# A change to a kernel

A Trainium2 kernel in raw Bass. Each change is traced through the code before it is run; then its result is given, and at the end why.

## The inputs

From the reference program:

~~~python
kernel_name = 'mk_gnn_resnorm_d1_gnn_r32_f2cac2'
_drawn_inputs = setup_inputs
def setup_inputs(seed: int=0):
    np.random.seed(seed)
    _w = jnp.asarray
    def _rec_inputs():
        import jax
        import jax.numpy as jnp
        _gk = jax.random.key(seed)
        x = -0.000202 + 1 * jax.random.normal(jax.random.fold_in(_gk, 1), (50000, 256), jnp.float32)
        src = jax.random.randint(jax.random.fold_in(_gk, 2), (50000,), 0, 50000, jnp.int32)
        dst = jnp.minimum((50000 * jax.random.uniform(jax.random.fold_in(_gk, 3), (50000,)) ** 2.0).astype(jnp.int32), 49999)
        _o = jnp.argsort(dst, stable=True)
        src = src[_o]
        dst = dst[_o]
        edge_attr_64 = -5.3897e-05 + 0.999841 * jax.random.normal(jax.random.fold_in(_gk, 12), (50000, 64), jnp.float32)
        edge_weight1 = jax.random.uniform(jax.random.fold_in(_gk, 13), (50000, 1), jnp.float32, 0.0, 0.999998)
        return (x, src, dst, edge_attr_64, edge_weight1)
    x, src, dst, edge_attr_64, edge_weight1 = _rec_inputs()
    def _L0_gnn_setup():
        import jax, jax.numpy as jnp
        import numpy as np
        LOG2 = float(np.log(2.0))
        def ssp(x):
            return jax.nn.softplus(x) - LOG2
        N_ATOMS, N_EDGES, N_HF, N_RBF = (25000, 12500, 256, 64)
        key = jax.random.key(seed)
        ks = jax.random.split(key, 16)
        s = 1.0 / np.sqrt(N_HF)
        sr = 1.0 / np.sqrt(N_RBF)
        return {'x': jax.random.normal(ks[0], (N_ATOMS, N_HF), jnp.float32), 'rbf': jax.random.normal(ks[1], (N_EDGES, N_RBF), jnp.float32), 'dist_cut': jax.random.uniform(ks[2], (N_EDGES, 1), jnp.float32), 'idx_i': jax.random.randint(ks[3], (N_EDGES,), 0, N_ATOMS), 'idx_j': jax.random.randint(ks[4], (N_EDGES,), 0, N_ATOMS), 'W_in2f': jax.random.normal(ks[5], (N_HF, N_HF), jnp.float32) * s, 'Wf1': jax.random.normal(ks[6], (N_RBF, N_HF), jnp.float32) * sr, 'bf1': jnp.zeros((N_HF,), jnp.float32), 'Wf2': jax.random.normal(ks[7], (N_HF, N_HF), jnp.float32) * s, 'bf2': jnp.zeros((N_HF,), jnp.float32), 'Wo1': jax.random.normal(ks[8], (N_HF, N_HF), jnp.float32) * s, 'bo1': jnp.zeros((N_HF,), jnp.float32), 'Wo2': jax.random.normal(ks[9], (N_HF, N_HF), jnp.float32) * s, 'bo2': jnp.zeros((N_HF,), jnp.float32)}
    _L0_gnn_all = _L0_gnn_setup()
    _L0_gnn_in = {k: v for k, v in _L0_gnn_all.items() if k in ('W_in2f', 'Wf1', 'bf1', 'Wf2', 'bf2', 'Wo1', 'bo1', 'Wo2', 'bo2')}
    del _L0_gnn_all
    return {'x': x, 'src': src, 'dst': dst, 'edge_attr_64': edge_attr_64, 'edge_weight1': edge_weight1, 'L0_gnn_W_in2f': _L0_gnn_in['W_in2f'], 'L0_gnn_Wf1': _L0_gnn_in['Wf1'], 'L0_gnn_bf1': _L0_gnn_in['bf1'], 'L0_gnn_Wf2': _L0_gnn_in['Wf2'], 'L0_gnn_bf2': _L0_gnn_in['bf2'], 'L0_gnn_Wo1': _L0_gnn_in['Wo1'], 'L0_gnn_bo1': _L0_gnn_in['bo1'], 'L0_gnn_Wo2': _L0_gnn_in['Wo2'], 'L0_gnn_bo2': _L0_gnn_in['bo2']}
def setup_inputs(seed=0):
    import zlib
    import numpy as np
    out = dict(_drawn_inputs(seed))
    spreads = {'L0_gnn_bf1': (0.0, 0.8),
     'L0_gnn_bf2': (0.0, 0.509),
     'L0_gnn_bo1': (0.0, 0.336),
     'L0_gnn_bo2': (0.0, 0.1)}
    factors = {}
    for name, (base, spread) in spreads.items():
        noise = np.random.default_rng([zlib.crc32(name.encode()), seed]).standard_normal(out[name].shape)
        drawn = base * np.exp(spread * noise) if base else spread * noise
        out[name] = jnp.asarray(drawn.astype(out[name].dtype))
    for name, factor in factors.items():
        out[name] = (out[name] * factor).astype(out[name].dtype)
    return out
~~~

## The kernel

This version passes the check below. Parts that the changes do not touch are left out, as marked.

~~~python
from contextlib import ExitStack
import concourse.bass as bass
from concourse import mybir
ALU = mybir.AluOpType
ACT = mybir.ActivationFunctionType
F32 = mybir.dt.float32
F32R = mybir.dt.float32r
# ... lines 8 to 15 stand in the diff
        self.n, self.par, self.nth, self.rows = number, parity, nth, rows
        self.p = rows // R
def wait(eng, sem, value):
    if isinstance(value, int) and value <= 0:
        return
    eng.wait_ge(sem, value)
def build(nc, t, out):
    N, D = t["x"].shape
    E = t["src"].shape[0]
    A = t["edge_attr_64"].shape[1]
    H = D // P
    ROWS = R * P
    assert D == 2 * P and 2 * A == P and E == N and E % R == 0
# ... lines 29 to 32 left out
    def run(eng, *stages):
        lags = [lag for _, lag in stages]
        first = max(lags) + 2
        first += (G - 1 - first) % 2
        rounds = (G - 1 - first) // 2
        def straight(steps):
            for s in steps:
                for stage, lag in stages:
                    if 0 <= s - lag < G:
                        stage(group(s - lag))
        straight(range(first))
        with eng.Fori(0, rounds) as i:
            for u in range(2):
                for stage, lag in stages:
                    k = first + u - lag
                    stage(Group(i * 2 + k, k % 2, i + (k // 2 + 1), ROWS))
        straight(range(first + 2 * rounds, G + max(lags)))
    acc = nc.dram_tensor("acc", [N + P, D], F32, kind="Internal").ap()
    with ExitStack() as ctx:
        def sb(name, shape, dt=F32):
            return ctx.enter_context(nc.sbuf_tensor(name, shape, dt))
        def sem(name):
            return ctx.enter_context(nc.semaphore(name))
        bank = [ctx.enter_context(nc.psum_tensor(f"bank{i}", [P, 512], F32)) for i in range(8)]
        ident = sb("ident", [P, P])
        below = sb("below", [P, P])
        ones = sb("ones", [2, P])
        ones_r = sb("ones_r", [2, P], F32R)
        w_in, wf2, wo1, wo2 = (sb(n, [P, H, D]) for n in ("w_in", "wf2", "wo1", "wo2"))
        w_in_h, w_in_l, wf2_h, wf2_l, wo1_h, wo1_l = (
            sb(n, [P, H, D], F32R) for n in ("w_in_h", "w_in_l", "wf2_h", "wf2_l", "wo1_h", "wo1_l"))
# ... lines 64 to 74 stand in the diff
        spare_i = sb("spare_i", [P, 1], I32)
        spare_f = sb("spare_f", [P, 1])
        to_spare = sb("to_spare", [P, R, G])
        half = sb("half", [P, 1])
        neg_half = sb("neg_half", [P, R])
        CLEAR = 10
        zeros = sb("zeros", [P, CLEAR * D])
        attr = sb("attr", [P, 2, R, 2, A])
        srcb = sb("srcb", [P, 2, ROWS], I32)
# ... lines 84 to 101 stand in the diff
        ssp2 = sb("ssp2", [P, 2, H, R, P])
        squares = msg
        total, neg_mean, square, veps, rstd = (sb(n, [P, 2, R]) for n in ("total", "neg_mean", "square", "veps", "rstd"))
        dve_own = sem("dve_own")
        const_in = sem("const_in")
        rows_in = sem("rows_in")
        rows_zero = sem("rows_zero")
        zeros_made = sem("zeros_made")
        rows_cast = sem("rows_cast")
        made = sem("made")
# ... lines 112 to 117 stand in the diff
        xg_in = [[sem(f"xg_in{u}{r}") for r in range(R)] for u in range(2)]
        added = sem("added")
        dst_ready = sem("dst_ready")
        src_ready = sem("src_ready")
        same_ready = sem("same_ready")
        earlier_ready, move_ready = sem("earlier_ready"), sem("move_ready")
        xt_ps = sem("xt_ps")
        xh_sb, xl_sb = sem("xh_sb"), sem("xl_sb")
# ... lines 126 to 145 stand in the diff
        veps_sb = sem("veps_sb")
# ... lines 147 to 153 stand in the diff
            return ap[bass.ds(g.n * ROWS, g.rows)]
        def col(table, r, g):
            return table[0:g.p, r, bass.ds(g.n, 1)]
        @block.sync
        def _(sp):
            sp.wait_ge(rows_zero, 1)
            flat = t["edge_weight1"].rearrange("e a -> (e a)")
            for dest, ap in ((rows_i[:, 0], t["src"]), (rows_i[:, 1], t["dst"]), (rows_f[:, 2], flat)):
                sp.dma_start(dest[0:G - 1, :], ap[0:(G - 1) * ROWS].rearrange("(g e) -> g e", e=ROWS)).then_inc(rows_in, 16)
                sp.dma_start(dest[G - 1:G, 0:TAIL], ap[(G - 1) * ROWS:E].rearrange("(g e) -> g e", e=TAIL)).then_inc(rows_in, 16)
            for k in range(2):
# ... lines 165 to 175 stand in the diff
                for k in range(2):
                    sp.dma_start(attr[0:g.p, g.par, :, k, :], rows_of(t["edge_attr_64"], g).rearrange("(p r) a -> p r a", r=R)).then_inc(attr_in[g.par], 16)
                wait(sp, same_ready, (g.n - 1) * R)
                sp.sem_inc(sp_step, 1)
                sp.dma_start(srcb[:, g.par, 0:g.rows], rows_of(t["src"], g).partition_broadcast(P)).then_inc(srcb_in[g.par], 16)
            run(sp, (load, 0))
            sp.wait_ge(added, 16 * R * G)
            def fetch_m(g):
                wait(sp, mt_ps, (g.n - 1) * H)
                sp.sem_inc(sp_step, 1)
                sp.dma_start(m_in[0:g.p, g.par].rearrange("p r d -> p (r d)"), rows_of(acc, g).rearrange("(p r) d -> p (r d)", r=R)).then_inc(m_got[g.par], 16)
            def fetch_x(g):
                wait(sp, res_sb, g.n - 1)
                sp.sem_inc(sp_step, 1)
                sp.dma_start(x_in[0:g.p, g.par].rearrange("p r d -> p (r d)"), rows_of(t["x"], g).rearrange("(p r) d -> p (r d)", r=R)).then_inc(x_got[g.par], 16)
            def store(g):
                wait(sp, norm_sb, g.n + 1)
                sp.sem_inc(sp_step, 1)
                sp.dma_start(rows_of(out, g).rearrange("(p r) d -> p (r d)", r=R), normed[0:g.p, g.par].rearrange("p r d -> p (r d)")).then_inc(stored[g.par], 16)
            run(sp, (fetch_m, 0), (fetch_x, 1), (store, 5))
            for u in range(2):
                sp.wait_ge(stored[u], 16 * len(range(u, G, 2)))
        @block.gpsimd
        def _(pool):
            pool.memset(ident[:], 0.0).then_inc(pool_step, 1)
# ... lines 201 to 206 left out
            pool.affine_select(out=ident[:], in_=ident[:], compare_op=ALU.not_equal, fill=1.0, base=0,
# ... lines 208 to 211 left out
            def gather(r):
                def stage(g):
                    wait(pool, dst_ready, g.n + 1)
                    wait(pool, xt_ps, (g.n - 1) * 2)
                    pool.sem_inc(pool_step, 1)
                    pool.indirect_dma_start(xg[g.par][r][0:g.p, :], None, t["x"],
                                            bass.IndirectOffsetOnAxis(ap=dst_ix[g.par][r][0:g.p, :], axis=0)).then_inc(xg_in[g.par][r], 16)
                return stage
            def scatter(r):
                def stage(g):
                    if isinstance(g.n, int) and g.n == 0 and r == 0:
                        pool.wait_ge(cleared, 16 * (CLEARS + 1))
                    wait(pool, src_ready, g.n + 1)
                    wait(pool, y_sb, g.n * 2 + r // 2 + 1)
                    wait(pool, added, (g.n * R + r) * 16)
                    pool.sem_inc(pool_step, 1)
                    pool.indirect_dma_start(acc, bass.IndirectOffsetOnAxis(ap=src_ix[g.par][r][0:g.p, :], axis=0),
                                            y[0:g.p, g.par, r], None, compute_op=ALU.add).then_inc(added, 16)
                return stage
            run(pool, (gather(0), 0), (gather(1), 0), (scatter(2), 4), (gather(2), 0), (scatter(3), 4), (gather(3), 0),
                (scatter(0), 3), (scatter(1), 3))
            def norm(g):
# ... lines 234 to 238 left out
                pool.sem_inc(pool_step, 1)
                for r in range(R):
                    last = pool.tensor_scalar(normed[0:g.p, g.par, r], res[0:g.p, g.par, r], neg_mean[0:g.p, g.par, r:r + 1],
                                              rstd[0:g.p, g.par, r:r + 1], ALU.add, ALU.mult)
                last.then_inc(norm_sb, 1)
            run(pool, (norm, 0))
        @block.tensor
        def _(pe):
            pe.wait_ge(made, 6)
            pe.wait_ge(rows_cast, 1)
            for k in range(3):
                if k == 2:
                    pe.wait_ge(rows_in, 16 * 6)
# ... lines 252 to 262 stand in the diff
                    for k in range(2):
                        pe.wait_ge(xg_in[g.par][2 * q + k], g.nth * 16)
                    wait(pe, xl_sb, (g.n - 1) * 2 + q + 1)
                    for h in range(H):
                        for k in range(2):
                            c = (h * 2 + k) * P
                            last = pe.transpose(bank[q][:, c:c + g.p], xg[g.par][2 * q + k][0:g.p, h * P:(h + 1) * P], ident[0:g.p, 0:g.p])
# ... lines 270 to 335 stand in the diff
                for h in range(H):
                    for r in range(R):
                        last = pe.transpose(bank[2 * g.par + h][:, r * P:r * P + g.p], m_in[0:g.p, g.par, r, h * P:(h + 1) * P], ident[0:g.p, 0:g.p])
                    last.then_inc(mt_ps, 1)
            def out2(g):
                pe.wait_ge(ssp2_sb, g.n * H + H)
                wait(pe, res_sb, g.n - 1)
                for q in range(2):
                    for k in range(2):
# ... lines 345 to 351 stand in the diff
        def _(act):
            act.preload_act_table_set("natural_log_exp_and_others")
            act.wait_ge(zeros_made, 1)
            act.wait_ge(rows_in, 16 * 6)
            act.wait_ge(const_in, 16 * CONSTS)
            for c in range(CLEARS):
                act.dma_start(acc[c * CLEAR * P:(c + 1) * CLEAR * P, :].rearrange("(p k) d -> p (k d)", k=CLEAR), zeros[:]).then_inc(cleared, 16)
            rest = N + P - CLEARS * CLEAR * P
            act.dma_start(acc[CLEARS * CLEAR * P:N + P, :].rearrange("(p k) d -> p (k d)", k=2), zeros[0:rest // 2, 0:2 * D]).then_inc(cleared, 16)
            def high(out_, in_, done):
                act.activation(out_, in_, ACT.Copy).then_inc(done, 1)
# ... lines 363 to 410 stand in the diff
                    act.wait_ge(y_ps, g.n * 2 + q + 1)
                    wait(act, added, ((g.n - 1) * R + 2 * q - 2) * 16)
# ... lines 413 to 424 stand in the diff
                    act.activation(lnz[:, h], expz[:, h], ACT.Ln, bias=half[:], scale=0.5).then_inc(ln2, 1)
            def deviation(g):
# ... lines 427 to 433 stand in the diff
        @block.vector
        def _(dve):
            dve.memset(rows_i[:], 0).then_inc(dve_own, 1)
            dve.memset(rows_f[:, 2], 0.0).then_inc(dve_own, 1)
            dve.wait_ge(dve_own, 2)
            dve.sem_inc(rows_zero, 1)
            dve.wait_ge(rows_in, 16 * 6)
            dve.tensor_copy(rows_f[:, 0:2], rows_i[:]).then_inc(rows_cast, 1)
            dve.wait_ge(made, 6)
            dve.tensor_copy(spare_f[:], spare_i[:]).then_inc(dve_own, 1)
            for k, table in enumerate((src_t, dst_t, wgt_t)):
                dve.wait_ge(tab_ps, k + 1)
                dve.tensor_copy(table[:].rearrange("p r g -> p (r g)"), bank[k][:, 0:R * G]).then_inc(dve_own, 1)
            dve.wait_ge(dve_own, 6)
            dve.tensor_scalar(to_spare[:], src_t[:], -1.0, spare_f[:, 0:1], ALU.mult, ALU.add).then_inc(tab_sb, 1)
# ... lines 449 to 467 stand in the diff
                for r in range(R):
                    last = dve.tensor_copy(dst_ix[g.par][r][0:g.p], col(dst_t, r, g))
                last.then_inc(dst_ready, 1)
# ... lines 471 to 486 stand in the diff
                dve.wait_ge(same_ready, g.n * R + R)
                for r in range(R):
                    dve.tensor_tensor_reduce(out=junk[0:g.p, r, 0:g.p], in0=same[0:g.p, g.par, r, 0:g.p].bitcast(F32), in1=below[0:g.p, 0:g.p],
                                             scale=1.0, scalar=0.0, op0=ALU.mult, op1=ALU.add,
                                             accum_out=earlier[0:g.p, g.par, r:r + 1]).then_inc(earlier_ready, 1)
            def target(g):
                dve.wait_ge(earlier_ready, g.n * R + R)
                dve.scalar_tensor_tensor(out=move[0:g.p], in0=earlier[0:g.p, g.par], scalar=0.0,
                                         in1=to_spare[0:g.p, :, bass.ds(g.n, 1)].squeeze(2), op0=ALU.is_gt, op1=ALU.mult).then_inc(move_ready, 1)
                dve.wait_ge(move_ready, g.n + 1)
                wait(dve, added, (g.n - 1) * R * 16)
# ... lines 498 to 555 stand in the diff
                for r in range(R):
                    if r % 2 == 0:
                        dve.wait_ge(o_ps, g.n * 2 + r // 2 + 1)
                    last = dve.scalar_tensor_tensor(out=res[0:g.p, g.par, r], in0=x_in[0:g.p, g.par, r], scalar=2.0,
                                                    in1=bank[4 + 2 * g.par + r // 2][0:g.p, (r % 2) * D:(r % 2 + 1) * D],
                                                    op0=ALU.mult, op1=ALU.add, accum_out=total[0:g.p, g.par, r:r + 1])
                last.then_inc(res_sb, 1)
                dve.wait_ge(res_sb, g.n + 1)
                dve.tensor_scalar(neg_mean[0:g.p, g.par], total[0:g.p, g.par], -1.0 / D, None, ALU.mult).then_inc(mean_sb, 1)
# ... lines 565 to 571 stand in the diff
    import concourse.bacc as bacc
    from concourse.bass_utils import run_bass_kernel_spmd
    nc = bacc.Bacc("TRN2", target_bir_lowering=False, num_devices=1)
    arrays, t = {}, {}
    for name, value in inputs.items():
        a = np.ascontiguousarray(value)
        arrays[f"in_{name}"] = a
        t[name] = nc.dram_tensor(f"in_{name}", a.shape, mybir.dt.from_np(a.dtype), kind="ExternalInput").ap()
    out = nc.dram_tensor("out_0", _OUT, F32, kind="ExternalOutput").ap()
    build(nc, t, out)
    return run_bass_kernel_spmd(nc, [arrays], core_ids=[0]).results[0]["out_0"]
~~~

## The check

Each version is built for the chip and then run in the instruction-level simulator with its race detector on. The run must end, and the outputs must be finite and agree with the reference within bounds. A version can fail by a data race, a semaphore race, a deadlock, NaN or inf, wrong values, a read of memory that it has not written, or a refusal by the build. The simulator fills memory that was never written with NaN and refuses most reads of bytes that still belong to an earlier tile. The race detector takes semaphore waits and drains, with what follows from them, as order. Queue order serves between TensorE's matmuls and transposes, except in the row-tile case below; on another engine it does not order a compute instruction's write after an earlier compute instruction's read, whatever the distance. It also counts as data races, when nothing orders them, two engines on one PSUM bank and 32-partition quadrant, reads included; two matmuls from different row tiles of one tiling mode into one bank and quadrant; and two Pool instructions in which different Q7 cores both read or both write the same 16 partitions, the cores being counted from each operand's start partition. A wait on an engine's compute instruction covers its earlier compute instructions. Most reads of SBUF or PSUM bytes last written under another tensor's name are refused, padding included.

## Change 1, to the kernel above

~~~diff
--- before.py
+++ after.py
@@ -8,8 +8,6 @@
 I32 = mybir.dt.int32
 P = 128
 R = 4
-LOG2 = 0.6931471805599453
-EXP_CAP = 40.0
 EPS = 1e-5
 class Group:
     def __init__(self, number, parity, nth, rows):
@@ -64,11 +62,14 @@
         wf1 = sb("wf1", [P, D])
         wf1_h = sb("wf1_h", [P, D], F32R)
         wf1_hl = sb("wf1_hl", [P, D], F32R)
-        bf1, bo1 = sb("bf1", [P, H]), sb("bo1", [P, H])
-        bo1s = sb("bo1s", [P, H])
-        b2 = sb("b2", [2, 2, D])
-        b2_h, b2_l = sb("b2_h", [2, 2, D], F32R), sb("b2_l", [2, 2, D], F32R)
-        b2_hl = sb("b2_hl", [2, 2, D], F32R)
+        bf1, bf2, bo1 = (sb(n, [P, H]) for n in ("bf1", "bf2", "bo1"))
+        neg_bf1, neg_bo1 = sb("neg_bf1", [P, H]), sb("neg_bo1", [P, H])
+        bf1_two, bo1_two = sb("bf1_two", [P, H, 2]), sb("bo1_two", [P, H, 2])
+        bias_w = sb("bias_w", [P, H])
+        bo2 = sb("bo2", [2, D])
+        bias_o = sb("bias_o", [2, D])
+        bias_o_h, bias_o_l = sb("bias_o_h", [2, D], F32R), sb("bias_o_l", [2, D], F32R)
+        bias_o_hl = sb("bias_o_hl", [2, D], F32R)
         rows_i = sb("rows_i", [P, 2, ROWS], I32)
         rows_f = sb("rows_f", [P, 3, ROWS])
         src_t, dst_t, wgt_t = (sb(n, [P, R, G]) for n in ("src_t", "dst_t", "wgt_t"))
@@ -84,18 +85,17 @@
         xg = [[sb(f"xg{u}{r}", [P, D]) for r in range(R)] for u in range(2)]
         dst_ix = [[sb(f"dst_ix{u}{r}", [P, 1], I32) for r in range(R)] for u in range(2)]
         src_ix = [[sb(f"src_ix{u}{r}", [P, 1], I32) for r in range(R)] for u in range(2)]
-        x_h, x_l = (sb(n, [P, 2, 2, 2 * H, P], F32R) for n in ("x_h", "x_l"))
+        x_h, x_l = (sb(n, [P, 2, H, R, P], F32R) for n in ("x_h", "x_l"))
         a_h, a_l = (sb(n, [P, R, P], F32R) for n in ("a_h", "a_l"))
-        zb, capped, expz, lnz, ssp = (sb(n, [P, H, 512]) for n in ("zb", "capped", "expz", "lnz", "ssp"))
+        absz, expz, lnz, ssp = (sb(n, [P, H, 512]) for n in ("absz", "expz", "lnz", "ssp"))
         ssp_h, ssp_l = (sb(n, [P, 2, H, R, P], F32R) for n in ("ssp_h", "ssp_l"))
         same = sb("same", [P, 2, R, P], F32R)
         junk = sb("junk", [P, R, P])
         earlier = sb("earlier", [P, 2, R])
         move = sb("move", [P, R])
-        h_sb = sb("h_sb", [P, 2, 2 * D])
-        msg = sb("msg", [P, R, D])
-        msg_h, msg_l = (sb(n, [P, R, D], F32R) for n in ("msg_h", "msg_l"))
-        sum_h, sum_l = (sb(n, [P, 2, 2 * H, P], F32R) for n in ("sum_h", "sum_l"))
+        h_sb, msg = (sb(n, [P, H, 512]) for n in ("h_sb", "msg"))
+        msg_h, msg_l = (sb(n, [P, H, R, P], F32R) for n in ("msg_h", "msg_l"))
+        m_h, m_l = (sb(n, [P, R, D], F32R) for n in ("m_h", "m_l"))
         y = sb("y", [P, 2, R, D])
         m_in, x_in, res = (sb(n, [P, 2, R, D]) for n in ("m_in", "x_in", "res"))
         normed = y
@@ -112,6 +112,8 @@
         cleared = sem("cleared")
         tab_ps = sem("tab_ps")
         tab_sb = sem("tab_sb")
+        two_made = sem("two_made")
+        bias_ps = sem("bias_ps")
         const_made = sem("const_made")
         attr_in = [sem(f"attr_in{u}") for u in range(2)]
         srcb_in = [sem(f"srcb_in{u}") for u in range(2)]
@@ -126,20 +128,20 @@
         at_ps = sem("at_ps")
         ah_sb, al_sb = sem("ah_sb"), sem("al_sb")
         z_ps = sem("z_ps")
-        zb_sb, cap_sb, exp_sb, ln_sb, ssp_sb, ssph_sb, sspl_sb = (
-            sem(n) for n in ("zb_sb", "cap_sb", "exp_sb", "ln_sb", "ssp_sb", "ssph_sb", "sspl_sb"))
+        abs_sb, exp_sb, ln_sb, ssp_sb, ssph_sb, sspl_sb = (
+            sem(n) for n in ("abs_sb", "exp_sb", "ln_sb", "ssp_sb", "ssph_sb", "sspl_sb"))
         h_ps, w_ps = sem("h_ps"), sem("w_ps")
         h_kept = sem("h_kept")
         msg_sb = sem("msg_sb")
         msgh_sb, msgl_sb = sem("msgh_sb"), sem("msgl_sb")
-        sum_ps = sem("sum_ps")
-        sumh_sb, suml_sb = sem("sumh_sb"), sem("suml_sb")
+        m_ps = sem("m_ps")
+        mh_sb, ml_sb = sem("mh_sb"), sem("ml_sb")
         y_ps, y_sb = sem("y_ps"), sem("y_sb")
         pool_step, sp_step = sem("pool_step"), sem("sp_step")
         m_got = [sem(f"m_got{u}") for u in range(2)]
         x_got = [sem(f"x_got{u}") for u in range(2)]
         mt_ps = sem("mt_ps")
-        cap2, exp2, ln2, ssp2_sb = (sem(n) for n in ("cap2", "exp2", "ln2", "ssp2_sb"))
+        abs2, exp2, ln2, ssp2_sb = (sem(n) for n in ("abs2", "exp2", "ln2", "ssp2_sb"))
         o_ps = sem("o_ps")
         res_sb, mean_sb = sem("res_sb"), sem("mean_sb")
         square_sb = sem("square_sb")
@@ -147,7 +149,7 @@
         rstd_sb, norm_sb = sem("rstd_sb"), sem("norm_sb")
         stored = [sem(f"stored{u}") for u in range(2)]
         block = ctx.enter_context(nc.Block())
-        CONSTS = 12
+        CONSTS = 13
         CLEARS = N // P // CLEAR
         assert N // P % CLEAR == 0
         def rows_of(ap, g):
@@ -165,11 +167,10 @@
                 sp.dma_start(wf1[k * A:(k + 1) * A, :], t["L0_gnn_Wf1"]).then_inc(const_in, 16)
             for w, name in ((w_in, "L0_gnn_W_in2f"), (wf2, "L0_gnn_Wf2"), (wo1, "L0_gnn_Wo1"), (wo2, "L0_gnn_Wo2")):
                 sp.dma_start(w[:], t[name].rearrange("(h p) n -> p h n", p=P)).then_inc(const_in, 16)
-            for b, name in ((bf1, "L0_gnn_bf1"), (bo1, "L0_gnn_bo1")):
+            for b, name in ((bf1, "L0_gnn_bf1"), (bf2, "L0_gnn_bf2"), (bo1, "L0_gnn_bo1")):
                 for h in range(H):
                     sp.dma_start(b[:, h:h + 1], t[name][h * P:(h + 1) * P].rearrange("(p a) -> p a", a=1)).then_inc(const_in, 16)
-            for k, name in enumerate(("L0_gnn_bf2", "L0_gnn_bo2")):
-                sp.dma_start(b2[:, k], t[name].partition_broadcast(2)).then_inc(const_in, 16)
+            sp.dma_start(bo2[:], t["L0_gnn_bo2"].partition_broadcast(2)).then_inc(const_in, 16)
             def load(g):
                 wait(sp, at_ps, g.n - 1)
                 sp.sem_inc(sp_step, 1)
@@ -252,11 +253,18 @@
                 for r in range(R):
                     last = pe.transpose(bank[k][:, r * G:(r + 1) * G], rows_f[0:G, k, r::R], ident[0:G, 0:G])
                 last.then_inc(tab_ps, 1)
+            pe.wait_ge(two_made, 1)
+            for m in range(H):
+                for k in range(H):
+                    pe.matmul(bank[3][:, 2 * m:2 * m + 2], wf2[:, k, m * P:(m + 1) * P], bf1_two[:, k], start=k == 0, stop=k == H - 1)
+            for k in range(H):
+                last = pe.matmul(bank[4][0:2, 0:D], bo1_two[:, k], wo2[:, k], start=k == 0, stop=k == H - 1)
+            last.then_inc(bias_ps, 1)
             pe.wait_ge(tab_sb, 1)
-            def three(o, stat_h, stat_l, mov_h, mov_l, closed):
+            def three(o, stat_h, stat_l, mov_h, mov_l):
                 terms = [ab for sh, sl, mh, ml in zip(stat_h, stat_l, mov_h, mov_l) for ab in ((sh, mh), (sh, ml), (sl, mh))]
                 for n, (a, b) in enumerate(terms):
-                    last = pe.matmul(o, a, b, start=n == 0, stop=closed and n == len(terms) - 1)
+                    last = pe.matmul(o, a, b, start=n == 0, stop=n == len(terms) - 1)
                 return last
             def turn_x(g):
                 for q in range(2):
@@ -270,66 +278,64 @@
                     last.then_inc(xt_ps, 1)
             def turn_a(g):
                 pe.wait_ge(attr_in[g.par], g.nth * 32)
-                wait(pe, zb_sb, g.n * H)
+                wait(pe, ssp_sb, g.n * H)
                 for r in range(R):
                     last = pe.transpose(bank[2][:, r * P:r * P + g.p],
                                         attr[0:g.p, g.par, r].rearrange("e k a -> e (k a)"), ident[0:g.p, 0:g.p])
                 last.then_inc(at_ps, 1)
             def filter1(g):
                 pe.wait_ge(al_sb, g.n + 1)
+                wait(pe, ssp_sb, g.n * H)
                 for h in range(H):
                     o = bank[2 + h][:].rearrange("m (r e) -> m r e", r=R)[:, :, 0:g.p]
                     pe.matmul(o, wf1_hl[:, h * P:(h + 1) * P], a_h[:, :, 0:g.p], start=True, stop=False)
                     last = pe.matmul(o, wf1_hl[:, h * P:(h + 1) * P], a_l[:, :, 0:g.p], start=False, stop=True)
                 last.then_inc(z_ps, 1)
-            def h_of(q):
-                def stage(g):
-                    pe.wait_ge(xl_sb, g.n * 2 + q + 1)
-                    wait(pe, h_kept, g.n * 2 + q)
+            def transposed(m, psum, w_h, w_l, in_h, in_l):
+                cols = slice(m * P, (m + 1) * P)
+                return three(psum, [w_h[:, k, cols] for k in range(H)], [w_l[:, k, cols] for k in range(H)], in_h, in_l)
+            def h_of(m):
+                def stage(g):
+                    if m == 0:
+                        pe.wait_ge(xl_sb, g.n * 2 + 2)
+                    wait(pe, h_kept, g.n * H + m)
+                    transposed(m, bank[4][:].rearrange("f (r e) -> f r e", r=R)[:, :, 0:g.p], w_in_h, w_in_l,
+                               [x_h[:, g.par, k, :, 0:g.p] for k in range(H)], [x_l[:, g.par, k, :, 0:g.p] for k in range(H)]).then_inc(h_ps, 1)
+                return stage
+            def w_of(m):
+                def stage(g):
+                    if m == 0:
+                        pe.wait_ge(sspl_sb, g.n * H + H)
+                    wait(pe, msg_sb, g.n * H + m)
+                    transposed(m, bank[5][:].rearrange("f (r e) -> f r e", r=R)[:, :, 0:g.p], wf2_h, wf2_l,
+                               [ssp_h[:, g.par, k, :, 0:g.p] for k in range(H)], [ssp_l[:, g.par, k, :, 0:g.p] for k in range(H)]).then_inc(w_ps, 1)
+                return stage
+            def out1(q):
+                def stage(g):
+                    if q == 0:
+                        pe.wait_ge(msgl_sb, g.n * H + H)
+                    wait(pe, ml_sb, g.n * R + 2 * q)
                     for k in range(2):
-                        last = three(bank[4][0:g.p, k * D:(k + 1) * D],
-                                     [x_h[:, g.par, q, h * 2 + k, 0:g.p] for h in range(H)], [x_l[:, g.par, q, h * 2 + k, 0:g.p] for h in range(H)],
-                                     [w_in_h[:, h] for h in range(H)], [w_in_l[:, h] for h in range(H)], True)
-                    last.then_inc(h_ps, 1)
-                return stage
-            def w_of(q):
-                def stage(g):
-                    pe.wait_ge(sspl_sb, g.n * H + H)
-                    wait(pe, msg_sb, g.n * R + 2 * q)
-                    for k in range(2):
-                        o, r = bank[5][0:g.p, k * D:(k + 1) * D], 2 * q + k
-                        three(o, [ssp_h[:, g.par, h, r, 0:g.p] for h in range(H)], [ssp_l[:, g.par, h, r, 0:g.p] for h in range(H)],
-                              [wf2_h[:, h] for h in range(H)], [wf2_l[:, h] for h in range(H)], False)
-                        last = pe.matmul(o, ones_r[:, 0:g.p], b2_hl[:, 0], start=False, stop=True)
-                    last.then_inc(w_ps, 1)
+                        last = three(bank[6][0:g.p, k * D:(k + 1) * D],
+                                     [msg_h[:, h, 2 * q + k, 0:g.p] for h in range(H)], [msg_l[:, h, 2 * q + k, 0:g.p] for h in range(H)],
+                                     [wo1_h[:, h] for h in range(H)], [wo1_l[:, h] for h in range(H)])
+                    last.then_inc(m_ps, 1)
                 return stage
             def summed(q):
                 def stage(g):
-                    pe.wait_ge(msgl_sb, g.n * 2 + q + 1)
-                    pe.wait_ge(same_ready, g.n * R + R)
-                    wait(pe, suml_sb, g.n * 2 + q)
-                    for k in range(2):
-                        for h in range(H):
-                            c = (k * H + h) * P
-                            pe.matmul(bank[6][:, c:c + g.p], msg_h[0:g.p, 2 * q + k, h * P:(h + 1) * P],
-                                      same[0:g.p, g.par, 2 * q + k, 0:g.p], start=True, stop=False)
-                            last = pe.matmul(bank[6][:, c:c + g.p], msg_l[0:g.p, 2 * q + k, h * P:(h + 1) * P],
-                                             same[0:g.p, g.par, 2 * q + k, 0:g.p], start=False, stop=True)
-                    last.then_inc(sum_ps, 1)
-                return stage
-            def out1(q):
-                def stage(g):
-                    pe.wait_ge(suml_sb, g.n * 2 + q + 1)
+                    pe.wait_ge(ml_sb, g.n * R + 2 * q + 2)
+                    if q == 0:
+                        pe.wait_ge(same_ready, g.n * R + R)
                     wait(pe, y_sb, g.n * 2 + q)
                     for k in range(2):
-                        last = three(bank[7][0:g.p, k * D:(k + 1) * D],
-                                     [sum_h[:, q, k * H + h, 0:g.p] for h in range(H)], [sum_l[:, q, k * H + h, 0:g.p] for h in range(H)],
-                                     [wo1_h[:, h] for h in range(H)], [wo1_l[:, h] for h in range(H)], True)
+                        r, o = 2 * q + k, bank[7][0:g.p, k * D:(k + 1) * D]
+                        pe.matmul(o, same[0:g.p, g.par, r, 0:g.p], m_h[0:g.p, r], start=True, stop=False)
+                        last = pe.matmul(o, same[0:g.p, g.par, r, 0:g.p], m_l[0:g.p, r], start=False, stop=True)
                     last.then_inc(y_ps, 1)
                 return stage
             pe.wait_ge(const_made, 1)
-            run(pe, (turn_x, 0), (turn_a, 0), (summed(1), 2), (h_of(0), 1), (w_of(0), 1), (out1(1), 2), (filter1, 0),
-                (h_of(1), 1), (summed(0), 1), (w_of(1), 1), (out1(0), 1))
+            run(pe, (turn_x, 0), (turn_a, 0), (summed(1), 3), (h_of(0), 1), (out1(0), 2), (w_of(0), 1), (filter1, 0),
+                (summed(0), 2), (h_of(1), 1), (out1(1), 2), (w_of(1), 1))
             def turn2(g):
                 pe.wait_ge(m_got[g.par], g.nth * 16)
                 wait(pe, ssp2_sb, (g.n - 1) * H)
@@ -345,7 +351,7 @@
                         o = bank[4 + 2 * g.par + q][0:g.p, k * D:(k + 1) * D]
                         for h in range(H):
                             pe.matmul(o, ssp2[:, g.par, h, 2 * q + k, 0:g.p], wo2[:, h, :], start=h == 0, stop=False)
-                        last = pe.matmul(o, ones_r[:, 0:g.p], b2_hl[:, 1], start=False, stop=True)
+                        last = pe.matmul(o, ones_r[:, 0:g.p], bias_o_hl[:], start=False, stop=True)
                     last.then_inc(o_ps, 1)
             run(pe, (turn2, 0), (out2, 1))
         @block.scalar
@@ -363,48 +369,48 @@
             def x_high(g):
                 for q in range(2):
                     act.wait_ge(xt_ps, g.n * 2 + q + 1)
-                    wait(act, h_ps, (g.n - 1) * 2)
-                    high(x_h[:, g.par, q, :, 0:g.p], bank[q][:].rearrange("f (b e) -> f b e", b=4)[:, :, 0:g.p], xh_sb)
+                    wait(act, h_ps, (g.n - 1) * H)
+                    high(x_h[:, g.par, :, 2 * q:2 * q + 2, 0:g.p], bank[q][:].rearrange("f (h k e) -> f h k e", h=H, k=2)[:, :, :, 0:g.p], xh_sb)
             def a_high(g):
                 act.wait_ge(at_ps, g.n + 1)
                 wait(act, z_ps, g.n)
                 high(a_h[:, :, 0:g.p], bank[2][:].rearrange("f (r e) -> f r e", r=R)[:, :, 0:g.p], ah_sb)
-            def z_bias(g):
+            def expo(g):
                 act.wait_ge(z_ps, g.n + 1)
                 for h in range(H):
-                    wait(act, ssp_sb, (g.n - 1) * H + h + 1)
-                    act.activation(zb[:, h], bank[2 + h][:], ACT.Identity, bias=bf1[:, h:h + 1]).then_inc(zb_sb, 1)
-            def expo(g):
-                for h in range(H):
-                    act.wait_ge(cap_sb, g.n * H + h + 1)
-                    act.activation(expz[:, h], capped[:, h], ACT.Exp).then_inc(exp_sb, 1)
+                    act.activation(absz[:, h], bank[2 + h][:], ACT.Abs, bias=bf1[:, h:h + 1]).then_inc(abs_sb, 1)
+                for h in range(H):
+                    act.wait_ge(abs_sb, g.n * H + h + 1)
+                    act.activation(expz[:, h], absz[:, h], ACT.Exp, scale=-1.0).then_inc(exp_sb, 1)
             def loga(g):
                 for h in range(H):
                     act.wait_ge(exp_sb, g.n * H + h + 1)
                     wait(act, ssp_sb, (g.n - 1) * H + h + 1)
                     act.activation(lnz[:, h], expz[:, h], ACT.Ln, bias=half[:], scale=0.5).then_inc(ln_sb, 1)
             def ssp_high(g):
-                wait(act, w_ps, (g.n - 1) * 2)
+                wait(act, w_ps, (g.n - 1) * H)
                 for h in range(H):
                     act.wait_ge(ssp_sb, g.n * H + h + 1)
                     high(ssp_h[:, g.par, h], ssp[:, h].rearrange("m (r e) -> m r e", r=R), ssph_sb)
-            def msg_high(q):
-                def stage(g):
-                    act.wait_ge(msg_sb, g.n * R + 2 * q + 2)
-                    wait(act, sum_ps, (g.n - 1) * 2 + q + 1)
-                    high(msg_h[0:g.p, 2 * q:2 * q + 2], msg[0:g.p, 2 * q:2 * q + 2], msgh_sb)
-                return stage
-            def keep_h(q):
-                def stage(g):
-                    act.wait_ge(h_ps, g.n * 2 + q + 1)
-                    wait(act, msg_sb, (g.n - 1) * R + 2 * q + 2)
-                    act.activation(h_sb[0:g.p, q], bank[4][0:g.p], ACT.Copy).then_inc(h_kept, 1)
-                return stage
-            def sum_high(q):
-                def stage(g):
-                    act.wait_ge(sum_ps, g.n * 2 + q + 1)
+            def keep_h(m):
+                def stage(g):
+                    act.wait_ge(h_ps, g.n * H + m + 1)
+                    wait(act, msg_sb, (g.n - 1) * H + m + 1)
+                    act.activation(h_sb[:, m], bank[4][:], ACT.Copy).then_inc(h_kept, 1)
+                return stage
+            def msg_high(m):
+                def stage(g):
+                    act.wait_ge(msg_sb, g.n * H + m + 1)
+                    wait(act, m_ps, g.n * 2)
+                    high(msg_h[:, m], msg[:, m].rearrange("f (r e) -> f r e", r=R), msgh_sb)
+                return stage
+            def m_high(q):
+                def stage(g):
+                    act.wait_ge(m_ps, g.n * 2 + q + 1)
                     wait(act, y_ps, (g.n - 1) * 2 + q + 1)
-                    high(sum_h[:, q, :, 0:g.p], bank[6][:].rearrange("f (b e) -> f b e", b=4)[:, :, 0:g.p], sumh_sb)
+                    for k in range(2):
+                        r = 2 * q + k
+                        act.activation(m_h[0:g.p, r], bank[6][0:g.p, k * D:(k + 1) * D], ACT.Copy, scale=col(wgt_t, r, g)).then_inc(mh_sb, 1)
                 return stage
             def keep_y(q):
                 def stage(g):
@@ -413,12 +419,15 @@
                     act.activation(y[0:g.p, g.par, 2 * q:2 * q + 2].rearrange("e k d -> e (k d)"), bank[7][0:g.p], ACT.Copy).then_inc(y_sb, 1)
                 return stage
             act.wait_ge(const_made, 1)
-            run(act, (x_high, 0), (a_high, 0), (sum_high(1), 2), (keep_h(0), 1), (msg_high(0), 1), (keep_y(1), 2), (z_bias, 0),
-                (keep_h(1), 1), (expo, 0), (sum_high(0), 1), (loga, 0), (msg_high(1), 1), (ssp_high, 0), (keep_y(0), 1))
+            run(act, (x_high, 0), (a_high, 0), (keep_y(1), 3), (keep_h(0), 1), (m_high(0), 2), (msg_high(0), 1),
+                (expo, 0), (keep_y(0), 2), (keep_h(1), 1), (loga, 0), (m_high(1), 2), (ssp_high, 0), (msg_high(1), 1))
             def softplus2(g):
                 for h in range(H):
-                    act.wait_ge(cap2, g.n * H + h + 1)
-                    act.activation(expz[:, h], capped[:, h], ACT.Exp).then_inc(exp2, 1)
+                    act.wait_ge(mt_ps, g.n * H + h + 1)
+                    act.activation(absz[:, h], bank[2 * g.par + h][:], ACT.Abs, bias=bo1[:, h:h + 1]).then_inc(abs2, 1)
+                for h in range(H):
+                    act.wait_ge(abs2, g.n * H + h + 1)
+                    act.activation(expz[:, h], absz[:, h], ACT.Exp, scale=-1.0).then_inc(exp2, 1)
                 for h in range(H):
                     act.wait_ge(exp2, g.n * H + h + 1)
                     wait(act, ssp2_sb, (g.n - 1) * H + h + 1)
@@ -427,7 +436,7 @@
                 act.wait_ge(mean_sb, g.n + 1)
                 wait(act, veps_sb, g.n - 1)
                 for r in range(R):
-                    last = act.activation(squares[0:g.p, r], res[0:g.p, g.par, r], ACT.Square,
+                    last = act.activation(squares[0:g.p, r // 2, r % 2 * D:(r % 2 + 1) * D], res[0:g.p, g.par, r], ACT.Square,
                                           bias=neg_mean[0:g.p, g.par, r:r + 1], accum_out=square[0:g.p, g.par, r:r + 1])
                 last.then_inc(square_sb, 1)
             run(act, (softplus2, 0), (deviation, 2))
@@ -449,19 +458,31 @@
             def low(out_, whole, high, done, count=1):
                 dve.tensor_tensor(out_, whole, high.bitcast(F32), ALU.subtract).then_inc(done, count)
             dve.wait_ge(const_in, 16 * CONSTS)
-            for w, wh in ((w_in, w_in_h), (wf2, wf2_h), (wo1, wo1_h), (wf1, wf1_h), (b2, b2_h)):
+            for two, one in ((bf1_two, bf1), (bo1_two, bo1)):
+                for k in range(2):
+                    dve.tensor_copy(two[:, :, k], one[:]).then_inc(dve_own, 1)
+            dve.wait_ge(dve_own, 10)
+            dve.sem_inc(two_made, 1)
+            for w, wh in ((w_in, w_in_h), (wf2, wf2_h), (wo1, wo1_h), (wf1, wf1_h)):
                 dve.tensor_copy(wh[:], w[:]).then_inc(dve_own, 1)
             dve.tensor_copy(wf1_hl[0:A], wf1[0:A]).then_inc(dve_own, 1)
             dve.tensor_copy(ones_r[:], ones[:]).then_inc(dve_own, 1)
-            dve.tensor_scalar(bo1s[:], bo1[:], LOG2, None, ALU.subtract).then_inc(dve_own, 1)
-            dve.wait_ge(dve_own, 14)
-            for w, wh, wl in ((w_in, w_in_h, w_in_l), (wf2, wf2_h, wf2_l), (wo1, wo1_h, wo1_l), (b2, b2_h, b2_l)):
+            for neg, b in ((neg_bf1, bf1), (neg_bo1, bo1)):
+                dve.tensor_scalar(neg[:], b[:], -1.0, None, ALU.mult).then_inc(dve_own, 1)
+            dve.wait_ge(bias_ps, 1)
+            dve.tensor_tensor(bias_w[:], bf2[:], bank[3][:, 0:2 * H:2], ALU.add).then_inc(dve_own, 1)
+            dve.tensor_tensor(bias_o[:], bo2[:], bank[4][0:2, 0:D], ALU.add).then_inc(dve_own, 1)
+            dve.wait_ge(dve_own, 20)
+            dve.tensor_copy(bias_o_h[:], bias_o[:]).then_inc(dve_own, 1)
+            for w, wh, wl in ((w_in, w_in_h, w_in_l), (wf2, wf2_h, wf2_l), (wo1, wo1_h, wo1_l)):
                 low(wl[:], w[:], wh[:], dve_own)
             low(wf1_hl[A:P], wf1[A:P], wf1_h[A:P], dve_own)
-            dve.wait_ge(dve_own, 19)
-            dve.tensor_scalar(b2[:], b2_l[:].bitcast(F32), ident[0:2, 1:2], None, ALU.mult).then_inc(dve_own, 1)
-            dve.wait_ge(dve_own, 20)
-            dve.scalar_tensor_tensor(out=b2_hl[:], in0=b2_h[:].bitcast(F32), scalar=ident[0:2, 0:1], in1=b2[:],
+            dve.wait_ge(dve_own, 25)
+            low(bias_o_l[:], bias_o[:], bias_o_h[:], dve_own)
+            dve.wait_ge(dve_own, 26)
+            dve.tensor_scalar(bias_o[:], bias_o_l[:].bitcast(F32), ident[0:2, 1:2], None, ALU.mult).then_inc(dve_own, 1)
+            dve.wait_ge(dve_own, 27)
+            dve.scalar_tensor_tensor(out=bias_o_hl[:], in0=bias_o_h[:].bitcast(F32), scalar=ident[0:2, 0:1], in1=bias_o[:],
                                      op0=ALU.mult, op1=ALU.add).then_inc(const_made, 1)
             def gather_ix(g):
                 wait(dve, xt_ps, (g.n - 1) * 2)
@@ -471,16 +492,16 @@
             def x_low(g):
                 for q in range(2):
                     dve.wait_ge(xh_sb, g.n * 2 + q + 1)
-                    wait(dve, h_ps, (g.n - 1) * 2)
-                    low(x_l[:, g.par, q, :, 0:g.p], bank[q][:].rearrange("f (b e) -> f b e", b=4)[:, :, 0:g.p],
-                        x_h[:, g.par, q, :, 0:g.p], xl_sb)
+                    wait(dve, h_ps, (g.n - 1) * H)
+                    low(x_l[:, g.par, :, 2 * q:2 * q + 2, 0:g.p], bank[q][:].rearrange("f (h k e) -> f h k e", h=H, k=2)[:, :, :, 0:g.p],
+                        x_h[:, g.par, :, 2 * q:2 * q + 2, 0:g.p], xl_sb)
             def a_low(g):
                 dve.wait_ge(ah_sb, g.n + 1)
                 wait(dve, z_ps, g.n)
                 low(a_l[:, :, 0:g.p], bank[2][:].rearrange("f (r e) -> f r e", r=R)[:, :, 0:g.p], a_h[:, :, 0:g.p], al_sb)
             def compare(g):
                 dve.wait_ge(srcb_in[g.par], g.nth * 16)
-                wait(dve, sum_ps, (g.n - 1) * 2)
+                wait(dve, y_ps, (g.n - 1) * 2)
                 for r in range(R):
                     dve.tensor_scalar(same[0:g.p, g.par, r, 0:g.p], srcb[0:g.p, g.par, r:R * g.p:R], col(src_t, r, g), None,
                                       ALU.is_equal).then_inc(same_ready, 1)
@@ -498,58 +519,48 @@
                 for r in range(R):
                     last = dve.tensor_tensor(src_ix[g.par][r][0:g.p], move[0:g.p, r:r + 1], col(src_t, r, g), ALU.add)
                 last.then_inc(src_ready, 1)
-            def message(q):
-                def stage(g):
-                    dve.wait_ge(h_kept, g.n * 2 + q + 1)
-                    dve.wait_ge(w_ps, g.n * 2 + q + 1)
-                    wait(dve, msgl_sb, (g.n - 1) * 2 + q + 1)
+            def message(m):
+                def stage(g):
+                    dve.wait_ge(h_kept, g.n * H + m + 1)
+                    dve.wait_ge(w_ps, g.n * H + m + 1)
+                    wait(dve, msgl_sb, (g.n - 1) * H + m + 1)
+                    dve.scalar_tensor_tensor(out=msg[:, m], in0=bank[5][:], scalar=bias_w[:, m:m + 1], in1=h_sb[:, m],
+                                             op0=ALU.add, op1=ALU.mult).then_inc(msg_sb, 1)
+                return stage
+            def msg_low(m):
+                def stage(g):
+                    dve.wait_ge(msgh_sb, g.n * H + m + 1)
+                    wait(dve, m_ps, g.n * 2)
+                    low(msg_l[:, m], msg[:, m].rearrange("f (r e) -> f r e", r=R), msg_h[:, m], msgl_sb)
+                return stage
+            def m_low(q):
+                def stage(g):
+                    wait(dve, y_ps, (g.n - 1) * 2 + q + 1)
+                    dve.wait_ge(mh_sb, g.n * R + 2 * q + 2)
                     for k in range(2):
-                        dve.scalar_tensor_tensor(out=msg[0:g.p, 2 * q + k], in0=bank[5][0:g.p, k * D:(k + 1) * D],
-                                                 scalar=col(wgt_t, 2 * q + k, g), in1=h_sb[0:g.p, q, k * D:(k + 1) * D],
-                                                 op0=ALU.mult, op1=ALU.mult).then_inc(msg_sb, 1)
-                return stage
-            def msg_low(q):
-                def stage(g):
-                    dve.wait_ge(msgh_sb, g.n * 2 + q + 1)
-                    wait(dve, sum_ps, (g.n - 1) * 2 + q + 1)
-                    low(msg_l[0:g.p, 2 * q:2 * q + 2], msg[0:g.p, 2 * q:2 * q + 2], msg_h[0:g.p, 2 * q:2 * q + 2], msgl_sb)
-                return stage
-            def sum_low(q):
-                def stage(g):
-                    dve.wait_ge(sumh_sb, g.n * 2 + q + 1)
-                    wait(dve, y_ps, (g.n - 1) * 2 + q + 1)
-                    low(sum_l[:, q, :, 0:g.p], bank[6][:].rearrange("f (b e) -> f b e", b=4)[:, :, 0:g.p], sum_h[:, q, :, 0:g.p], suml_sb)
-                return stage
-            def cap(g):
-                for h in range(H):
-                    dve.wait_ge(zb_sb, g.n * H + h + 1)
-                    wait(dve, exp_sb, (g.n - 1) * H + h + 1)
-                    dve.tensor_scalar(capped[:, h], zb[:, h], EXP_CAP, None, ALU.min).then_inc(cap_sb, 1)
+                        r = 2 * q + k
+                        dve.scalar_tensor_tensor(out=m_l[0:g.p, r], in0=bank[6][0:g.p, k * D:(k + 1) * D], scalar=col(wgt_t, r, g),
+                                                 in1=m_h[0:g.p, r].bitcast(F32), op0=ALU.mult, op1=ALU.subtract).then_inc(ml_sb, 1)
+                return stage
             def softplus(g):
                 for h in range(H):
                     dve.wait_ge(ln_sb, g.n * H + h + 1)
                     wait(dve, sspl_sb, (g.n - 1) * H + h + 1)
-                    dve.scalar_tensor_tensor(out=ssp[:, h], in0=zb[:, h], scalar=LOG2, in1=lnz[:, h],
-                                             op0=ALU.subtract, op1=ALU.max).then_inc(ssp_sb, 1)
+                    dve.scalar_tensor_tensor(out=ssp[:, h], in0=bank[2 + h][:], scalar=neg_bf1[:, h:h + 1], in1=lnz[:, h],
+                                             op0=ALU.max, op1=ALU.add).then_inc(ssp_sb, 1)
             def ssp_low(g):
-                wait(dve, w_ps, (g.n - 1) * 2)
+                wait(dve, w_ps, (g.n - 1) * H)
                 for h in range(H):
                     dve.wait_ge(ssph_sb, g.n * H + h + 1)
                     low(ssp_l[:, g.par, h], ssp[:, h].rearrange("m (r e) -> m r e", r=R), ssp_h[:, g.par, h], sspl_sb)
-            run(dve, (gather_ix, 0), (x_low, 1), (a_low, 1), (sum_low(1), 3), (message(0), 2), (msg_low(0), 2), (cap, 1),
-                (compare, 1), (sum_low(0), 2), (softplus, 1), (message(1), 2), (ssp_low, 1), (msg_low(1), 2), (target, 2))
-            def cap_2(g):
-                for h in range(H):
-                    dve.wait_ge(mt_ps, g.n * H + h + 1)
-                    wait(dve, exp2, (g.n - 1) * H + h + 1)
-                    dve.tensor_scalar(capped[:, h], bank[2 * g.par + h][:], bo1[:, h:h + 1], EXP_CAP,
-                                      ALU.add, ALU.min).then_inc(cap2, 1)
+            run(dve, (x_low, 2), (a_low, 2), (m_low(0), 4), (message(0), 3), (gather_ix, 0), (msg_low(0), 3),
+                (compare, 2), (softplus, 2), (m_low(1), 4), (ssp_low, 2), (message(1), 3), (msg_low(1), 3), (target, 3))
             def softplus_2(g):
                 wait(dve, o_ps, (g.n - 1) * 2)
                 for h in range(H):
                     dve.wait_ge(ln2, g.n * H + h + 1)
                     dve.scalar_tensor_tensor(out=ssp2[:, g.par, h].rearrange("m r n -> m (r n)"), in0=bank[2 * g.par + h][:],
-                                             scalar=bo1s[:, h:h + 1], in1=lnz[:, h], op0=ALU.add, op1=ALU.max).then_inc(ssp2_sb, 1)
+                                             scalar=neg_bo1[:, h:h + 1], in1=lnz[:, h], op0=ALU.max, op1=ALU.add).then_inc(ssp2_sb, 1)
             def residual(g):
                 dve.wait_ge(x_got[g.par], g.nth * 16)
                 wait(dve, norm_sb, g.n - 1)
@@ -565,7 +576,7 @@
             def variance(g):
                 dve.wait_ge(square_sb, g.n + 1)
                 dve.tensor_scalar(veps[0:g.p, g.par], square[0:g.p, g.par], 1.0 / D, EPS, ALU.mult, ALU.add).then_inc(veps_sb, 1)
-            run(dve, (cap_2, 0), (variance, 3), (residual, 2), (softplus_2, 0))
+            run(dve, (variance, 3), (residual, 2), (softplus_2, 0))
 _OUT = (50000, 256)
 def kernel(**inputs):
     import numpy as np
~~~

### Trace

1. The diff, in order.
 - Constants: `LOG2` and `EXP_CAP` go.
 - SBUF: `bf2`, `neg_*`, `*_two`, `bias_w` and `bias_o*` arrive. `x_h/x_l`, `h_sb`, `msg` and `msg_h/msg_l` change layout; `m_h/m_l` replace `sum_h/sum_l`; `absz` replaces `zb` and `capped`.
 - Semaphores: `two_made`, `bias_ps`, `abs_sb`, `abs2`, `m_ps`, `mh_sb` and `ml_sb` are new. `CONSTS` becomes 13.
 - PE: bias products go into banks 3 and 4. `turn_a` and `filter1` wait on `ssp_sb`. `h_of` and `w_of` give transposed results, `out1` moves to bank 6 and `summed` to bank 7, and the stage list is new.
 - ACT: `expo` takes Abs from PSUM; `m_high` is new, and the order is new.
 - DVE: constant preparation, `compare` on `y_ps`, `message`, `m_low`, `softplus` and the stage lags. In the second phase `cap_2` goes.

2. Constant counts. The loads are 2 for wf1, 4 weights, 3·2 biases and 1 for `bo2`, which makes 13 and matches `CONSTS`. `dve_own` stands at 6 after the tables. Four `two` copies give 10, the weights 14, `wf1_hl` and `ones_r` 16, the negations 18, and `bias_w` and `bias_o` 20. Then come 21, three lows to 24, `wf1_hl` to 25, `bias_o_l` 26 and the product 27. Every wait (10, 20, 25, 26, 27) agrees.

3. Are the bias products sound? `bf1_two[:, k]` is [128, 2], and `bank[3][:, 2*m:2*m+2]` is read as `0:2*H:2`, columns 0 and 2. Group m=1 opens only after m=0 has closed, so clearing the bank's bits harms no open sum (the Trainium skill's PSUM page says that `first_mm` clears bits, not data). DVE reads after `bias_ps`, and PE reuses the banks after `const_made`.

4. Arithmetic. max(z, -b) + ln(0.5·exp(-|z+b|) + 0.5) equals ssp(z+b) - b. The missing b returns as Wf2ᵀ·bf1 in `bias_w`, and as bo1·Wo2 in `bias_o`. The edge weight moves past Wo1, which is linear per edge row, and `same` is symmetric. Values agree.

5. PSUM and reuse on the new path. `m_low(q)` waits `mh_sb` for both of ACT's reads of bank 6, and `out1` waits `ml_sb, g.n * R + 2 * q` before overwriting it. `expz` written by `expo(g)` follows `z_ps`, which follows `ssp_sb` at g·2, which follows the Ln reads of g-1. No open pair appears there.

6. The second phase without `cap_2`: Abs(g) overwrites `absz` after ACT itself has waited `exp2` for g-1. Exp(g) waits `abs2`, and that covers the earlier Ln reads of `expz`. `squares` uses [2, 512] of `msg`, which fits. DVE step s needs only `ln2` of s, `o_ps` of s-2 and `square_sb` of s-3, all reachable. This part closes.

7. Progress in phase one. PE step s runs turn_x(s), turn_a(s), summed(1)(s-3), h_of(0)(s-1), out1(0)(s-2), w_of(0)(s-1), filter1(s), summed(0)(s-2), h_of(1)(s-1), out1(1)(s-2), w_of(1)(s-1). DVE step s runs x_low(s-2), a_low(s-2), m_low(0)(s-4), message(0)(s-3), gather_ix(s), msg_low(0)(s-3), compare(s-2), softplus(s-2), and the rest.

8. Can `msg_high(0)` of g, waiting `m_ps, g.n * 2`, block? It needs out1(1) of g-1, which follows filter1(g+1), summed(0)(g-1) and h_of(1)(g) on PE. These need a_low(g+1), m_low(0)(g-1) and keep_h(0)(g), each ahead of the blocked point on its own queue. That wait is satisfiable.

9. Can `compare` block? It now holds `wait(dve, y_ps, (g.n - 1) * 2)`. `summed(q)` raises `y_ps` by one for each group and half.
 - g=0 and g=1: the values are -2 and 0, so no wait.
 - g=2: the value is 2, meaning both summed(0)(0) and summed(1)(0).
 PE issues summed(0)(0) at step 2, and `y_ps` becomes 1. It issues summed(1)(0), lag 3, at step 3.

10. What stands before summed(1)(0) in PE's queue? At step 3 turn_x(3) comes first. It needs x_low(2), which stands earlier than compare(2) on DVE, and gathers whose index comes from gather_ix(3) at DVE step 3. It can pass. Next comes turn_a(3), with `wait(pe, ssp_sb, g.n * H)` = 6. `ssp_sb` gains two for each group, so 6 needs softplus(0), (1) and (2).

11. Where is softplus(2)? At DVE step 4 the list has `(compare, 2), (softplus, 2)`, so compare(2) precedes softplus(2). The cycle is: compare(2) waits for `y_ps` 2 from summed(1)(0); summed(1)(0) sits behind turn_a(3); turn_a(3) waits for `ssp_sb` 6 from softplus(2); softplus(2) sits behind compare(2).

12. Does anything break it? Only `summed` increments `y_ps`, and only `softplus` increments `ssp_sb`. Both engines execute their waits in queue order, and `run` issues these steps straight in the prologue in the listed order. The old code had `zb_sb` from ACT in `turn_a` and `sum_ps` in `compare`, so no such loop ran through DVE's softplus. A middle group g repeats the pattern: compare(g) needs summed(1)(g-2), behind turn_a(g+1), which needs softplus(g).

13. Remaining places. The tail group has 336 rows and p=84; whole-bank reads of banks 4 and 5 find columns left by full groups, so finite values. The Pool order of `added` still matches `keep_y`. No earlier fault is seen; the stall falls at the third group, before any output. The forecast is a stall on every schedule, with DVE at compare(2) and PE at turn_a(3).

Verdict before the run: it deadlocks (chance of passing: 3 in 100).

### Result

The version deadlocked.

~~~text
DeadlockException: Deadlock detected!
simulate(): machine quiescent with 27 timeline(s) still parked — deadlock:
  core 0 I-1171: parked on SemWait { wait: SyncWait { sync_type: semaphore, id: 141, ant_name: Some("ssp_sb"), wait_mode: sem_ge_imm, wait_value: Some(6), wait_reg: None }, receive_overhead_ns: 29 }
  core 0 I-132: parked on SemWait { wait: SyncWait { sync_type: semaphore, id: 128, ant_name: Some("same_ready"), wait_mode: sem_ge_reg, wait_value: None, wait_reg: Some("SP_tmp_129") }, receive_overhead_ns: 0 }
  core 0 I-2136: parked on SemWait { wait: SyncWait { sync_type: semaphore, id: 141, ant_name: Some("ssp_sb"), wait_mode: sem_ge_imm, wait_value: Some(5), wait_reg: None }, receive_overhead_ns: 8 }
  core 0 I-2913: parked on SemWait { wait: SyncWait { sync_type: semaphore, id: 153, ant_name: Some("y_ps"), wait_mode: sem_ge_imm, wait_value: Some(2), wait_reg: None }, receive_overhead_ns: 7 }
[cut]
~~~

## Trying a fix

Steps 9 to 11 found it: `ssp_sb` 6 is `turn_a(3)` and `y_ps` 2 is `compare(2)`. The wait guards `same` and must stay. `compare` must follow `softplus(g)` and also `m_low(1)(g-2)`, which `summed(1)(g-2)` needs; moving only `turn_a` would leave that second loop.

~~~diff
--- before.py
+++ after.py
@@ -555,5 +555,5 @@
                     low(ssp_l[:, g.par, h], ssp[:, h].rearrange("m (r e) -> m r e", r=R), ssp_h[:, g.par, h], sspl_sb)
             run(dve, (x_low, 2), (a_low, 2), (m_low(0), 4), (message(0), 3), (gather_ix, 0), (msg_low(0), 3),
-                (compare, 2), (softplus, 2), (m_low(1), 4), (ssp_low, 2), (message(1), 3), (msg_low(1), 3), (target, 3))
+                (softplus, 2), (m_low(1), 4), (ssp_low, 2), (message(1), 3), (msg_low(1), 3), (compare, 2), (target, 3))
             def softplus_2(g):
                 wait(dve, o_ps, (g.n - 1) * 2)
~~~

When DVE reaches compare(g), softplus(g) and m_low(1)(g-2) are already behind it, so PE can pass turn_a(g+1) and run summed(1)(g-2). The target beside it is one group older, so its input is ready; same_ready comes later, yet summed(0)(g) stands two PE steps on. No count or buffer changes. The remaining risk is a race or a value fault in the new arithmetic that the stall hid. Chance of passing: 85 in 100.

The patched version passed the check.

The run confirms that the second loop named in the try is closed too, and that no race or value fault was hidden behind the stall in the simulator; the patched version was not run on a chip. The patch cures the fault by order alone, with every wait kept. It gives up issuing `compare` ahead of `softplus` and the later DVE stages. The code also allows the place right after `m_low(1)`.

## Why change 1 failed

The rule comes from the code: each engine takes its stages in the order given to `run`, and a semaphore wait holds everything behind it.

In the earlier kernel `compare` waited `sum_ps`, with `summed(1)` at lag 2, and `turn_a` waited `zb_sb`, which ACT raised one group ahead of softplus.

A chip would hang too: the waits are unsatisfiable, which the Trainium skill's page on debugging hangs lists as a cause.

The trace in hindsight. The forecast was right, by the real cause. Steps 9 to 11 decided it. The trace did not name the shorter loop: `summed(1)` of group 0 waits `ml_sb` 4 from `m_low(1)` of group 0, which DVE issues behind `compare(2)`.

Step 6 is false in "DVE step s needs only `ln2` of s, `o_ps` of s-2 and `square_sb` of s-3": `residual` also waits `x_got[g.par]` and `norm_sb, g.n - 1`, and its own `res_sb`. The result does not depend on it.

Step 8 is false for change 1 in "That wait is satisfiable" once g reaches 2. Its list leaves out that `turn_a(g+1)` and `filter1(g+1)` wait `ssp_sb`. For g=2 that is `softplus(2)`, which stands behind `compare(2)`. ACT does not reach that wait in the stalled run, because `ssp_high(2)` already waits for `ssp_sb` 5.

The counts in step 2 (13 loads; 10, 20, 25, 26, 27) recount correctly. The patched version keeps the arithmetic of step 4 and the bank reuse of steps 3 and 5, so those doubts are settled for the simulator.

To carry over. When a change moves a wait to a semaphore raised by a later pipeline stage, or changes lags, write each engine's stage list for one step and follow the waits across engines for the first group whose threshold is positive. Check that the producer does not sit behind a stage that needs something the waiting engine issues later.
